# A change to a kernel

A Trainium2 kernel in raw Bass. Each change is traced through the code before it is run; then its result is given, and at the end why.

## The inputs

The reference program's inputs, by name, type and shape:

~~~text
x: float32 [64, 128, 256]
adj: float32 [64, 128, 128]
nodemask: float32 [64, 128]
L0_gnn_Wqk: float32 [256, 512]
L0_gnn_Wv: float32 [256, 256]
L1_gnn_W1: float32 [512, 256]
L1_gnn_b1: float32 [512]
L1_gnn_gamma: float32 [512]
L1_gnn_beta: float32 [512]
L1_gnn_W2: float32 [256, 512]
L1_gnn_b2: float32 [256]
~~~

## The kernel

This version passes the check below. Parts that the changes do not touch are left out, as marked.

~~~python
from contextlib import ExitStack
import concourse.bass as bass
from concourse import mybir
ALU = mybir.AluOpType
ACT = mybir.ActivationFunctionType
F32 = mybir.dt.float32
F32R = mybir.dt.float32r
AX_X = mybir.AxisListType.X
P = 128
EPS = 1e-5
class Group:
    def __init__(self, it, k):
        self.n = it * 2 + k
        self.half = it + k // 2
        self.par = k % 2
def wait(eng, sem, value):
    if isinstance(value, int) and value <= 0:
        return
    eng.wait_ge(sem, value)
def plain(eng, sem):
    eng.wait_ge(sem, 1)
def build_program(nc, x, adj, nodemask, Wqk, Wv, W1, b1, gamma, beta, W2, b2, out):
    B, N, D = x.shape
    DH = W1.shape[0]
    GR = 4
    NG = B // GR
    DC = D // P
    HC = DH // P
    GN = GR * N
    W2N = D + 2
    assert N == P and DC == 2 and HC == 4 and GN == 512 and NG % 2 == 0
    with ExitStack() as ctx:
        def sb(name, shape, dt=F32):
            return ctx.enter_context(nc.sbuf_tensor(name, shape, dt))
        def sem(name):
            return ctx.enter_context(nc.semaphore(name))
        ident = sb("ident", [P, P])
        neg_half = sb("neg_half", [P, GR])
        ones_mean = sb("ones_mean", [P, P])
        b2_rows = sb("b2_rows", [P, D])
        cbeta = sb("cbeta", [P, D])
        vec_rows = sb("vec_rows", [3 * HC, P])
        vec_cols = sb("vec_cols", [P, 3 * HC])
        m_hi, m_lo = sb("m_hi", [P, DC, D], F32R), sb("m_lo", [P, DC, D], F32R)
        wv_hi, wv_lo = sb("wv_hi", [P, DC, D], F32R), sb("wv_lo", [P, DC, D], F32R)
        w1_hi, w1_lo = sb("w1_hi", [P, DC, DH], F32R), sb("w1_lo", [P, DC, DH], F32R)
        w2_hi, w2_lo = sb("w2_hi", [P, HC, W2N], F32R), sb("w2_lo", [P, HC, W2N], F32R)
# ... lines 48 to 52 left out
        xt = sb("xt", [P, DC, GN])
        xt_hi, xt_lo = sb("xt_hi", [P, DC, GN], F32R), sb("xt_lo", [P, DC, GN], F32R)
# ... lines 55 to 107 left out
        wqk_raw = sb("wqk_raw", [P, DC, 2 * D])
        wv_raw = sb("wv_raw", [P, DC, D])
        w1_raw = sb("w1_raw", [P, HC, D])
        w2_raw = sb("w2_raw", [P, DC, DH])
        wq_t = h[:, 0, :].rearrange("p (a d) -> p a d", a=DC)
        wk_t = h[:, 1, :].rearrange("p (a d) -> p a d", a=DC)
        w2_t = sq[:, 0:2, :].rearrange("p a (b d) -> p (a b) d", d=D)
        w2_g = sq[:, 2:4, :].rearrange("p a (b d) -> p (a b) d", d=D)
        w2_c = h[:, 2:4, :].rearrange("p a (b d) -> p (a b) d", d=D)
        beta_rows = xt[:, 0, :].rearrange("p (a d) -> p a d", a=HC)
        ps = ctx.enter_context(nc.psum_tensor("ps", [P, 8, 512], F32))
        X_T, A_T, SMALL = (0, 2), 3, 2
        ps_xt = ps[:, 0:2, :]
# ... lines 121 to 124 left out
        W_BANK = (4, 5, 6, 7)
        ps_c2 = ps[:, 6:8, :].rearrange("p a (b d) -> p (a b) d", d=D)
        s = {name: sem(name) for name in """
            w_loaded ident_zero ident_ready consts_ready setup_tr setup_copied m_done m_hi_ready m_lo_ready
            vec_ready w2g_ready cb_done w2c_ready setup_act setup_dve
            xt_done at_done t_done s_done pt_done v_done wt_done pcol_done g_done z_done w1_done w2_done qt_done c2_done
            xt_ready xt_hi_ready xt_lo_ready tt_ready am_ready w_ready wrow_ready wmax_ready wbias_ready e_ready
            einv_ready prow_ready pcol_ready
# ... lines 133 to 138 left out
        loaded = [sem("loaded_even"), sem("loaded_odd")]
        stored = [sem("stored_even"), sem("stored_odd")]
        LOADS = 5
        block = ctx.enter_context(nc.Block())
        @block.sync
        def _(sp):
            def load(g):
                rows = bass.ds(g.n * GR, GR)
                sp.dma_start(x_in[:, g.par], x[rows].rearrange("b n d -> n b d")).then_inc(loaded[g.par], 16)
                sp.dma_start(a_in[:, g.par], adj[rows].rearrange("b n e -> n b e")).then_inc(loaded[g.par], 16)
                sp.dma_start(edge_in[:, g.par], adj[rows, 0, :].partition_broadcast(P)).then_inc(loaded[g.par], 16)
                sp.dma_start(mask_in[:, g.par], nodemask[rows].partition_broadcast(P)).then_inc(loaded[g.par], 16)
                sp.dma_start(mrow_in[:, g.par], nodemask[rows]).then_inc(loaded[g.par], 16)
            def load_over(old, new):
                wait(sp, s["mv1_ready"], old.n + 1)
                wait(sp, s["he_ready"], old.n + 1)
                load(new)
            def store(g):
                plain(sp, s["w_loaded"])
                sp.wait_ge(s["y_ready"], g.n * GR + GR)
                sp.dma_start(out[bass.ds(g.n * GR, GR)].rearrange("b n d -> n b d"), y[:, g.par]).then_inc(
                    stored[g.par], 16)
            load(Group(0, 0))
            sp.dma_start(wqk_raw[:], Wqk.rearrange("(c p) a -> p c a", p=P)).then_inc(s["w_loaded"], 16)
            sp.dma_start(wv_raw[:], Wv.rearrange("(c p) a -> p c a", p=P)).then_inc(s["w_loaded"], 16)
            sp.dma_start(w1_raw[:], W1.rearrange("(c p) a -> p c a", p=P)).then_inc(s["w_loaded"], 16)
            sp.dma_start(w2_raw[:], W2.rearrange("(c p) a -> p c a", p=P)).then_inc(s["w_loaded"], 16)
            for i, v in enumerate((b1, gamma, beta)):
                sp.dma_start(vec_rows[i * HC:(i + 1) * HC], v.rearrange("(c p) -> c p", p=P)).then_inc(
                    s["w_loaded"], 16)
            sp.dma_start(b2_rows[:], b2.partition_broadcast(P)).then_inc(s["w_loaded"], 16)
            load(Group(0, 1))
            for k in range(2):
                load_over(Group(0, k), Group(0, k + 2))
            with sp.Fori(1, NG // 2 - 1) as it:
                for k in range(2):
                    store(Group(it - 1, k))
                    load_over(Group(it, k), Group(it, k + 2))
            for k in range(NG - 4, NG):
                store(Group(0, k))
            for par in range(2):
                sp.wait_ge(stored[par], 16 * (NG // 2))
        @block.tensor
        def _(pe):
            def split_product(o, w, m, first, last):
                for j, (a, b) in enumerate(((1, 0), (0, 1), (0, 0))):
                    mm = nc.tensor.matmul(o, w[a], m[b], start=first and j == 0, stop=last and j == 2)
                return mm
            def setup():
                pe.wait_ge(s["w_loaded"], 16 * 8)
                pe.wait_ge(s["ident_ready"], 1)
                nc.tensor.transpose(ps[:, 7, 0:3 * HC], vec_rows[:], ident[0:3 * HC, 0:3 * HC]).then_inc(
                    s["setup_tr"], 1)
                for part in range(2):
                    for a in range(DC):
                        for c in range(DC):
                            mm = nc.tensor.transpose(ps[:, part, a * D + c * P:a * D + (c + 1) * P],
                                                     wqk_raw[:, c, part * D + a * P:part * D + (a + 1) * P], ident[:])
                    mm.then_inc(s["setup_tr"], 1)
                for c in range(DC):
                    for hc in range(HC):
                        mm = nc.tensor.transpose(ps[:, 3 + c, hc * P:(hc + 1) * P],
                                                 w1_raw[:, hc, c * P:(c + 1) * P], ident[:])
                mm.then_inc(s["setup_tr"], 1)
                for hc in range(HC):
                    for c in range(DC):
                        off = (hc % 2) * D + c * P
                        mm = nc.tensor.transpose(ps[:, 5 + hc // 2, off:off + P],
                                                 w2_raw[:, c, hc * P:(hc + 1) * P], ident[:])
                mm.then_inc(s["setup_tr"], 1)
                pe.wait_ge(s["setup_copied"], 2)
                for c in range(DC):
                    for a in range(DC):
                        mm = nc.tensor.matmul(ps[:, 2, c * D:(c + 1) * D], wq_t[:, a, c * P:(c + 1) * P],
                                              wk_t[:, a, :], start=a == 0, stop=a == DC - 1)
                mm.then_inc(s["m_done"], 1)
                pe.wait_ge(s["w2g_ready"], 2)
                pe.wait_ge(s["consts_ready"], 1)
                for hc in range(HC):
                    nc.tensor.matmul(ps[:, 7, 0:D], ones_mean[:], w2_g[:, hc, :], start=hc == 0, stop=hc == HC - 1)
                for hc in range(HC):
                    mm = nc.tensor.matmul(ps[:, 7, D:2 * D], beta_rows[:, hc, :], w2_t[:, hc, :],
                                          start=hc == 0, stop=hc == HC - 1)
                mm.then_inc(s["cb_done"], 1)
            def transpose_inputs(m):
                pe.wait_ge(loaded[m.par], 16 * LOADS * (m.half + 1))
                wait(pe, s["r1_ready"], m.n * GR)
                for c in range(DC):
                    for k in range(GR):
                        mm = nc.tensor.transpose(ps_xt[:, c, k * N:(k + 1) * N],
                                                 x_in[:, m.par, k, c * P:(c + 1) * P], ident[:])
                mm.then_inc(s["xt_done"], 1)
            def transpose_adj(m):
                wait(pe, s["ssq_ready"], m.n - 1)
                for k in range(GR):
                    mm = nc.tensor.transpose(ps_at[:, k, :], a_in[:, m.par, k, :], ident[:])
                mm.then_inc(s["at_done"], 1)
            def t_product(n):
                pe.wait_ge(s["xt_lo_ready"], n.n + 1)
                for co in range(DC):
                    for c in range(DC):
                        mm = split_product(ps_xt[:, co, :],
                                           (m_hi[:, c, co * P:(co + 1) * P], m_lo[:, c, co * P:(co + 1) * P]),
                                           (xt_hi[:, c, :], xt_lo[:, c, :]), c == 0, c == DC - 1)
                mm.then_inc(s["t_done"], 1)
            def s_product(n):
                pe.wait_ge(s["tt_ready"], n.n + 1)
                pe.wait_ge(s["xt_ready"], n.n + 1)
                for k in range(GR):
                    for c in range(DC):
                        mm = nc.tensor.matmul(ps_s[:, k, :], tt[:, c, k * N:(k + 1) * N], xt[:, c, k * N:(k + 1) * N],
                                              start=c == 0, stop=c == DC - 1)
                mm.then_inc(s["s_done"], 1)
            def p_transposes(n):
                pe.wait_ge(s["pn_ready"], n.n + 1)
                pe.wait_ge(s["ht_ready"], n.n + 1)
                for k in range(GR):
                    mm = nc.tensor.transpose(ps_at[:, k, :], pn[:, k, :], ident[:])
                mm.then_inc(s["pt_done"], 1)
            def v_product(n, ks):
                for k in ks:
                    for c in range(DC):
                        mm = split_product(ps_v[:, k, :], (xt_hi[:, c, k * N:(k + 1) * N],
                                                           xt_lo[:, c, k * N:(k + 1) * N]),
                                           (wv_hi[:, c, :], wv_lo[:, c, :]), c == 0, c == DC - 1)
                    mm.then_inc(s["v_done"], 1)
            def w_transpose(n):
                pe.wait_ge(s["w_ready"], n.n * GR + GR)
                nc.tensor.transpose(ps[0:GR, 2, 0:N], w_col[:], ident[:]).then_inc(s["wt_done"], 1)
            def p_transpose(n):
                plain(pe, s["ident_ready"])
                pe.wait_ge(s["prow_ready"], n.n + 1)
                nc.tensor.transpose(ps[:, 2, N:N + GR], p_row[:], ident[0:GR, 0:GR]).then_inc(s["pcol_done"], 1)
            def g_product(n):
                pe.wait_ge(s["rr_ready"], n.n + 1)
                pe.wait_ge(s["pcol_ready"], n.n + 1)
                for k in range(GR):
                    mm = nc.tensor.matmul(ps_s[:, k, :], ht[:, k, :], rr[:, k, :], start=True, stop=True)
                mm.then_inc(s["g_done"], 1)
# ... lines 278 to 308 left out
            def q_transposes(g):
                pe.wait_ge(s["q_ready"], g.n + 1)
                for k in range(GR):
                    mm = nc.tensor.transpose(ps_at[:, k, :], q[:, k * N:(k + 1) * N], ident[:])
                mm.then_inc(s["qt_done"], 1)
            def c2_product(g):
                for k in range(GR):
                    pe.wait_ge(s["u_ready"], g.n * GR + k + 1)
                    mm = nc.tensor.matmul(ps_c2[:, k, :], gp[:, g.par, k, :], u[:, k, :], start=True, stop=True)
                mm.then_inc(s["c2_done"], 1)
            def step(g, n, m, last):
                if g:
                    z_product(g)
                if n:
                    t_product(n)
                if last:
                    c2_product(last)
                if g:
                    w1_product(g)
                if n:
                    s_product(n)
                    p_transposes(n)
                    v_product(n, (0, 1))
                    w_transpose(n)
                    v_product(n, (2, 3))
                if g:
                    w2_product(g, 0)
                if n:
                    p_transpose(n)
                if g:
                    w2_product(g, 1)
                    w2_product(g, 2)
                    if n:
                        pe.wait_ge(s["rr_ready"], n.n + 1)
                    else:
                        pe.wait_ge(s["ssq_ready"], g.n)
                    q_transposes(g)
                    w2_product(g, 3)
                if m:
                    transpose_inputs(m)
                if n:
                    g_product(n)
                if m:
                    transpose_adj(m)
            setup()
            pe.wait_ge(s["setup_act"], 1)
            pe.wait_ge(s["setup_dve"], 1)
            transpose_inputs(Group(0, 0))
            transpose_adj(Group(0, 0))
            step(None, Group(0, 0), Group(0, 1), None)
            step(Group(0, 0), Group(0, 1), Group(0, 2), None)
            step(Group(0, 1), Group(0, 2), Group(0, 3), Group(0, 0))
            with pe.Fori(1, NG // 2 - 1) as it:
# ... lines 362 to 365 left out
            c2_product(Group(0, NG - 1))
        @block.scalar
        def _(act):
            def setup():
                act.wait_ge(s["setup_tr"], 2)
                nc.scalar.copy(wq_t, ps[:, 0, :].rearrange("p (a d) -> p a d", a=DC)).then_inc(s["setup_copied"], 1)
                act.wait_ge(s["w_loaded"], 16 * 8)
                nc.scalar.copy(wv_hi[:], wv_raw[:]).then_inc(s["m_hi_ready"], 1)
                act.wait_ge(s["setup_tr"], 4)
                nc.scalar.copy(w1_hi[:], ps[:, 3:5, :]).then_inc(s["m_hi_ready"], 1)
                act.wait_ge(s["m_done"], 1)
                nc.scalar.copy(m_hi[:], ps[:, 2, :].rearrange("p (a d) -> p a d", a=DC)).then_inc(s["m_hi_ready"], 1)
                act.wait_ge(s["cb_done"], 1)
                act.wait_ge(s["w2c_ready"], 1)
                nc.scalar.copy(cbeta[:], ps[:, 7, D:2 * D]).then_inc(s["m_hi_ready"], 1)
                nc.scalar.copy(w2_hi[:, :, 0:D], w2_c).then_inc(s["setup_act"], 1)
            def zt_high(g):
                act.wait_ge(s["z_done"], g.n + 1)
                nc.scalar.copy(zt_hi[:], ps_zt).then_inc(s["zt_hi_ready"], 1)
            def t_copy(n):
                act.wait_ge(s["t_done"], n.n + 1)
                nc.scalar.copy(tt[:], ps_xt).then_inc(s["tt_ready"], 1)
            def hidden(g):
                for hc in range(HC):
                    act.wait_ge(s["w1_done"], g.n * HC + hc + 1)
                    if hc == 0:
                        wait(act, s["h_lo_ready"], g.n * HC)
                    nc.scalar.activation(h[:, hc, :], ps[:, W_BANK[hc], :], ACT.Relu,
                                         bias=vec_cols[:, hc:hc + 1]).then_inc(s["h_ready"], 1)
                    act.wait_ge(s["h_ready"], g.n * HC + hc + 1)
                    nc.scalar.copy(h_hi[:, hc, :], h[:, hc, :]).then_inc(s["h_hi_ready"], 1)
                wait(act, s["q1_ready"], g.n)
                nc.scalar.activation(sq[:], h[:], ACT.Square).then_inc(s["sq_ready"], 1)
            def final_norm(g):
                act.wait_ge(s["nmr_ready"], g.n + 1)
                wait(act, stored[g.par], 16 * g.half)
                for k in range(GR):
                    nc.scalar.activation(y[:, g.par, k, :], f[:, k, :], ACT.Identity, bias=nmr[:, k:k + 1],
                                         scale=rstd2[:, k:k + 1]).then_inc(s["y_ready"], 1)
            def softmax_exp(n):
                act.wait_ge(s["wbias_ready"], n.n + 1)
                nc.scalar.activation(e_row[:], w_row[:], ACT.Exp, bias=w_bias[:], scale=1.0 / 16.0,
                                     accum_out=e_sum[:]).then_inc(s["e_ready"], 1)
            def u_copy(g):
                for k in range(GR):
                    act.wait_ge(s["w2_done"], g.n * GR + k + 1)
                    if k == 0:
                        wait(act, s["u_ready"], g.n * GR)
                    nc.scalar.copy(u0[:, k, :], ps[:, W_BANK[k], 0:W2N]).then_inc(s["u0_ready"], 1)
            def g_copy(n):
                act.wait_ge(s["g_done"], n.n + 1)
                wait(act, s["c2_done"], n.n - 1)
                nc.scalar.copy(gp[:, n.par], ps_s).then_inc(s["gp_ready"], 1)
            def xt_copy(m):
                act.wait_ge(s["xt_done"], m.n + 1)
                nc.scalar.copy(xt[:], ps_xt).then_inc(s["xt_ready"], 1)
            def xt_high(m):
                act.wait_ge(s["xt_ready"], m.n + 1)
                nc.scalar.copy(xt_hi[:], xt[:]).then_inc(s["xt_hi_ready"], 1)
            def step(g, n, m, last):
                if g:
                    zt_high(g)
                if n:
                    t_copy(n)
                if g:
                    hidden(g)
                if n:
                    softmax_exp(n)
                if last:
                    final_norm(last)
                if g:
                    u_copy(g)
                if m:
                    xt_copy(m)
                if n:
                    g_copy(n)
                if m:
                    xt_high(m)
            setup()
            xt_copy(Group(0, 0))
            xt_high(Group(0, 0))
            step(None, Group(0, 0), Group(0, 1), None)
            step(Group(0, 0), Group(0, 1), Group(0, 2), None)
            step(Group(0, 1), Group(0, 2), Group(0, 3), Group(0, 0))
            with act.Fori(1, NG // 2 - 1) as it:
# ... lines 451 to 455 left out
        @block.vector
        def _(dve):
            V = nc.vector
            def setup():
                dve.wait_ge(s["setup_tr"], 1)
                V.tensor_copy(vec_cols[:], ps[:, 7, 0:3 * HC]).then_inc(s["vec_ready"], 1)
                dve.wait_ge(s["setup_tr"], 3)
                V.tensor_copy(wk_t, ps[:, 1, :].rearrange("p (a d) -> p a d", a=DC)).then_inc(s["setup_copied"], 1)
                dve.wait_ge(s["setup_tr"], 5)
                dve.wait_ge(s["vec_ready"], 1)
                dve.wait_ge(s["consts_ready"], 1)
                V.tensor_copy(w2_t, ps[:, 5:7, :].rearrange("p a (b d) -> p (a b) d", d=D)).then_inc(s["w2g_ready"], 1)
                for hc in range(HC):
                    V.tensor_scalar(beta_rows[:, hc, :], ones_mean[:], vec_cols[:, 2 * HC + hc:2 * HC + hc + 1],
                                    float(DH), ALU.mult, ALU.mult)
                for hc in range(HC):
                    off = (hc % 2) * D
                    ins = V.tensor_scalar(w2_g[:, hc, :], ps[:, 5 + hc // 2, off:off + D],
                                          vec_cols[:, HC + hc:HC + hc + 1], None, ALU.mult)
                ins.then_inc(s["w2g_ready"], 1)
                dve.wait_ge(s["m_hi_ready"], 2)
                V.tensor_tensor(wv_lo[:], wv_raw[:], wv_hi[:].bitcast(F32), ALU.subtract)
                V.tensor_tensor(w1_lo[:], ps[:, 3:5, :], w1_hi[:].bitcast(F32), ALU.subtract)
                dve.wait_ge(s["m_hi_ready"], 3)
                V.tensor_tensor(m_lo[:], ps[:, 2, :].rearrange("p (a d) -> p a d", a=DC), m_hi[:].bitcast(F32),
                                ALU.subtract)
                dve.wait_ge(s["cb_done"], 1)
                dve.wait_ge(s["w2g_ready"], 2)
                V.tensor_tensor(w2_c, w2_g, ps[:, 7, 0:D].unsqueeze(1).to_broadcast([P, HC, D]),
                                ALU.subtract).then_inc(s["w2c_ready"], 1)
                dve.wait_ge(s["setup_act"], 1)
                dve.wait_ge(s["w2c_ready"], 1)
                V.tensor_tensor(w2_lo[:, :, 0:D], w2_c, w2_hi[:, :, 0:D].bitcast(F32),
                                ALU.subtract).then_inc(s["setup_dve"], 1)
            def xt_low(m):
                dve.wait_ge(s["xt_hi_ready"], m.n + 1)
                V.tensor_tensor(xt_lo[:], xt[:], xt_hi[:].bitcast(F32), ALU.subtract).then_inc(s["xt_lo_ready"], 1)
            def final_stats(g):
                dve.wait_ge(s["c2_done"], g.n + 1)
                dve.wait_ge(s["base_ready"], g.n + 1)
# ... lines 496 to 498 left out
                for k in range(GR):
                    ins = V.bn_stats(st2[:, k, :], f[:, k, :])
                ins.then_inc(s["st2_ready"], 1)
                plain(dve, s["vec_ready"])
                dve.wait_ge(s["st2_ready"], g.n + 1)
                for k in range(GR):
                    ins = V.bn_aggr(mv2[:, k, :], st2[:, k, :])
                ins.then_inc(s["mv2_ready"], 1)
                dve.wait_ge(s["mv2_ready"], g.n + 1)
                V.tensor_scalar(ve2[:], mv2[:, :, 1], EPS, None, ALU.add).then_inc(s["ve2_ready"], 1)
            def final_bias(g):
                dve.wait_ge(s["rstd2_ready"], g.n + 1)
                V.scalar_tensor_tensor(out=nmr[:], in0=mv2[:, :, 0], scalar=-1.0, in1=rstd2[:], op0=ALU.mult,
                                       op1=ALU.mult).then_inc(s["nmr_ready"], 1)
            def zt_low(g):
                dve.wait_ge(s["zt_hi_ready"], g.n + 1)
                V.tensor_tensor(zt_lo[:], ps_zt, zt_hi[:].bitcast(F32), ALU.subtract).then_inc(s["zt_lo_ready"], 1)
            def incidence(n):
                dve.wait_ge(loaded[n.par], 16 * LOADS * (n.half + 1))
                wait(dve, s["pn_ready"], n.n)
                V.tensor_scalar(hn[:], a_in[:, n.par], 0.0, None, ALU.not_equal).then_inc(s["hn_ready"], 1)
                dve.wait_ge(s["at_done"], n.n + 1)
                wait(dve, s["g_done"], n.n)
                V.tensor_scalar(ht[:], ps_at, 0.0, None, ALU.not_equal).then_inc(s["ht_ready"], 1)
                dve.wait_ge(s["ht_ready"], n.n + 1)
                V.tensor_reduce(cnt[:], ht[:], AX_X, ALU.add).then_inc(s["cnt_ready"], 1)
                dve.wait_ge(s["cnt_ready"], n.n + 1)
                V.tensor_scalar(cnt1[:], cnt[:], 1.0, None, ALU.max).then_inc(s["cnt1_ready"], 1)
                dve.wait_ge(s["cnt1_ready"], n.n + 1)
                V.reciprocal(be[:], cnt1[:]).then_inc(s["be_ready"], 1)
# ... lines 529 to 543 left out
            def dots(n):
                dve.wait_ge(s["am_ready"], n.n + 1)
                dve.wait_ge(s["s_done"], n.n + 1)
                for k in range(GR):
                    V.tensor_tensor_reduce(dot_junk[:, k, :], ps_s[:, k, :], am[:, k, :], 1.0, 0.0, ALU.mult, ALU.add,
                                           w_col[:, k:k + 1]).then_inc(s["w_ready"], 1)
            def r_scale(n):
                dve.wait_ge(s["pt_done"], n.n + 1)
                dve.wait_ge(s["be_ready"], n.n + 1)
                V.tensor_tensor(rr[:], ps_at, be[:].unsqueeze(2).to_broadcast([P, GR, N]),
                                ALU.mult).then_inc(s["rr_ready"], 1)
            def softmax_max(n):
                dve.wait_ge(s["wt_done"], n.n + 1)
                V.tensor_tensor(w_row[:], ps[0:GR, 2, 0:N], mrow_in[:, n.par], ALU.mult).then_inc(s["wrow_ready"], 1)
                dve.wait_ge(s["wrow_ready"], n.n + 1)
                V.tensor_reduce(w_max[:], w_row[:], AX_X, ALU.max).then_inc(s["wmax_ready"], 1)
                dve.wait_ge(s["wmax_ready"], n.n + 1)
                V.tensor_scalar(w_bias[:], w_max[:], -1.0 / 16.0, None, ALU.mult).then_inc(s["wbias_ready"], 1)
            def softmax_scale(n):
                dve.wait_ge(s["e_ready"], n.n + 1)
                V.reciprocal(e_inv[:], e_sum[:]).then_inc(s["einv_ready"], 1)
                dve.wait_ge(s["einv_ready"], n.n + 1)
                V.tensor_scalar(p_row[:], e_row[:], e_inv[:], None, ALU.mult).then_inc(s["prow_ready"], 1)
# ... lines 567 to 575 left out
            def x1_stats(n):
                for k in range(GR):
                    dve.wait_ge(s["r1_ready"], n.n * GR + k + 1)
                    V.bn_stats(st1[:, k, :], r1[:, k, :]).then_inc(s["st1_ready"], 1)
# ... lines 580 to 587 left out
            def x1_apply(n):
                dve.wait_ge(s["rstd1_ready"], n.n + 1)
                wait(dve, s["base_ready"], n.n - 1)
                for k in range(GR):
                    V.tensor_scalar(x1[:, n.par, k, :], r1[:, k, :], mv1[:, k, 0:1], rstd1[:, k:k + 1],
                                    ALU.subtract, ALU.mult).then_inc(s["x1_ready"], 1)
# ... lines 594 to 605 left out
            def u_rows(g):
                dve.wait_ge(s["rs_ready"], g.n + 1)
                wait(dve, s["c2_done"], g.n)
                for k in range(GR):
                    V.scalar_tensor_tensor(out=u[:, k, :], in0=u0[:, k, 0:D], scalar=rs[:, k:k + 1], in1=cbeta[:],
                                           op0=ALU.mult, op1=ALU.add).then_inc(s["u_ready"], 1)
            def step(g, n, m, last):
                if g:
                    zt_low(g)
                if n:
                    incidence(n)
                if last:
                    final_stats(last)
                if g:
                    hidden_low(g, 0)
                if n:
                    degrees(n)
                if g:
                    for hc in range(1, HC):
                        hidden_low(g, hc)
                if last:
                    final_bias(last)
                if n:
                    dots(n)
                    r_scale(n)
                    softmax_max(n)
                    softmax_scale(n)
                    residual(n)
                    x1_stats(n)
                    x1_aggregate(n)
                if g:
                    square_sums(g)
                if n:
                    x1_apply(n)
                if g:
                    hidden_stats(g)
                if m:
                    xt_low(m)
                if g:
                    u_rows(g)
            setup()
            xt_low(Group(0, 0))
            step(None, Group(0, 0), Group(0, 1), None)
            step(Group(0, 0), Group(0, 1), Group(0, 2), None)
            step(Group(0, 1), Group(0, 2), Group(0, 3), Group(0, 0))
            with dve.Fori(1, NG // 2 - 1) as it:
# ... lines 652 to 658 left out
        def _(pool):
            Q = nc.gpsimd
            def setup():
                Q.memset(ident[:], 0.0).then_inc(s["ident_zero"], 1)
                pool.wait_ge(s["ident_zero"], 1)
                Q.affine_select(out=ident[:], in_=ident[:], compare_op=ALU.not_equal, fill=1.0, base=0,
                                pattern=[[-1, P]], channel_multiplier=1).then_inc(s["ident_ready"], 1)
                Q.memset(neg_half[:], -0.5)
                Q.memset(w2_hi[:, :, D:W2N].bitcast(F32), 1.0 / DH)
                Q.memset(w2_lo[:, :, D:W2N].bitcast(F32), 0.0)
                Q.memset(ones_mean[:], 1.0 / DH).then_inc(s["consts_ready"], 1)
                pool.wait_ge(s["consts_ready"], 1)
            def masked_adj(n):
                pool.wait_ge(loaded[n.par], 16 * LOADS * (n.half + 1))
                wait(pool, s["w_ready"], n.n * GR)
                Q.tensor_tensor(am[:], a_in[:, n.par], mask_in[:, n.par], ALU.mult).then_inc(s["am_ready"], 1)
            def base_rows(g):
                pool.wait_ge(s["x1_ready"], g.n * GR + GR)
                Q.tensor_tensor(base0[:], x1[:, g.par], b2_rows[:].unsqueeze(1).to_broadcast([P, GR, D]),
                                ALU.add).then_inc(s["base0_ready"], 1)
                pool.wait_ge(s["base0_ready"], g.n + 1)
                wait(pool, s["f_ready"], g.n)
                Q.tensor_tensor(base[:], base0[:], x1[:, g.par], ALU.add).then_inc(s["base_ready"], 1)
            def final_rstd(g):
                pool.wait_ge(s["ve2_ready"], g.n + 1)
                wait(pool, s["y_ready"], g.n * GR)
                Q.tensor_tensor(rstd2[:], ve2[:], neg_half[:], ALU.pow).then_inc(s["rstd2_ready"], 1)
            def edge_weights(n):
                pool.wait_ge(s["hn_ready"], n.n + 1)
                wait(pool, s["deg_ready"], n.n)
                Q.tensor_tensor(he[:], hn[:], edge_in[:, n.par], ALU.mult).then_inc(s["he_ready"], 1)
            def scaled_incidence(n):
                pool.wait_ge(s["dn_ready"], n.n + 1)
                wait(pool, s["pt_done"], n.n)
                Q.tensor_tensor(pn[:], hn[:], dn[:].unsqueeze(2).to_broadcast([P, GR, N]),
                                ALU.mult).then_inc(s["pn_ready"], 1)
            def square_blocks(g):
                pool.wait_ge(s["sq_ready"], g.n + 1)
                Q.tensor_tensor(q1[:], sq[:, 0:2, :], sq[:, 2:4, :], ALU.add).then_inc(s["q1_ready"], 1)
                pool.wait_ge(s["q1_ready"], g.n + 1)
                wait(pool, s["qt_done"], g.n)
                Q.tensor_tensor(q[:], q1[:, 0, :], q1[:, 1, :], ALU.add).then_inc(s["q_ready"], 1)
            def hidden_rstd(g):
                pool.wait_ge(s["hve_ready"], g.n + 1)
                wait(pool, s["u_ready"], g.n * GR)
                Q.tensor_tensor(rs[:], hve[:], neg_half[:], ALU.pow).then_inc(s["rs_ready"], 1)
            def x1_rstd(n):
                pool.wait_ge(s["ve1_ready"], n.n + 1)
                Q.tensor_tensor(rstd1[:], ve1[:], neg_half[:], ALU.pow).then_inc(s["rstd1_ready"], 1)
            def step(g, n, last):
                if n:
                    masked_adj(n)
                    edge_weights(n)
                    scaled_incidence(n)
                if last:
                    final_rstd(last)
                if g:
                    base_rows(g)
                    square_blocks(g)
                if n:
                    x1_rstd(n)
                if g:
                    hidden_rstd(g)
            setup()
            pool.wait_ge(s["w_loaded"], 16 * 8)
            step(None, Group(0, 0), None)
            step(Group(0, 0), Group(0, 1), None)
            step(Group(0, 1), Group(0, 2), Group(0, 0))
            with pool.Fori(1, NG // 2 - 1) as it:
                for k in range(2):
# ... lines 729 to 732 left out
_INS = ['x', 'adj', 'nodemask', 'L0_gnn_Wqk', 'L0_gnn_Wv', 'L1_gnn_W1', 'L1_gnn_b1', 'L1_gnn_gamma', 'L1_gnn_beta',
        'L1_gnn_W2', 'L1_gnn_b2']
def kernel(**inputs):
# ... lines 736 to 741 left out
    for name in _INS:
        a = _np.ascontiguousarray(inputs[name])
        arrays[f"in_{name}"] = a
        args.append(nc.dram_tensor(f"in_{name}", a.shape, _mybir.dt.from_np(a.dtype), kind="ExternalInput").ap())
    shape = inputs['x'].shape
    args.append(nc.dram_tensor("out_x", shape, _mybir.dt.float32, kind="ExternalOutput").ap())
# ... lines 748 to 751 left out
~~~

## The check

Each version is built for the chip and then run in the instruction-level simulator with its race detector on. The run must end, and the outputs must be finite and agree with the reference within bounds. A version can fail by a data race, a semaphore race, a deadlock, NaN or inf, wrong values, a read of memory that it has not written, or a refusal by the build. The simulator fills memory that was never written with NaN and refuses most reads of bytes that still belong to an earlier tile.

## Change 1, to the kernel above

~~~diff
--- before.py
+++ after.py
@@ -114,7 +114,7 @@
         w2_t = sq[:, 0:2, :].rearrange("p a (b d) -> p (a b) d", d=D)
         w2_g = sq[:, 2:4, :].rearrange("p a (b d) -> p (a b) d", d=D)
         w2_c = h[:, 2:4, :].rearrange("p a (b d) -> p (a b) d", d=D)
-        beta_rows = xt[:, 0, :].rearrange("p (a d) -> p a d", a=HC)
+        beta_rows = f[:, 0:2, :].rearrange("p a (b d) -> p (a b) d", d=P)
         ps = ctx.enter_context(nc.psum_tensor("ps", [P, 8, 512], F32))
         X_T, A_T, SMALL = (0, 2), 3, 2
         ps_xt = ps[:, 0:2, :]
@@ -125,8 +125,9 @@
         W_BANK = (4, 5, 6, 7)
         ps_c2 = ps[:, 6:8, :].rearrange("p a (b d) -> p (a b) d", d=D)
         s = {name: sem(name) for name in """
-            w_loaded ident_zero ident_ready consts_ready setup_tr setup_copied m_done m_hi_ready m_lo_ready
-            vec_ready w2g_ready cb_done w2c_ready setup_act setup_dve
+            wqk_loaded wv_loaded w12_loaded ident_zero ident_ready consts_ready setup_tr setup_copied m_done
+            m_hi_ready m_lo_ready wv_hi_ready wv_lo_ready w1_hi_ready w1_lo_ready w2_hi_ready w2_lo_ready
+            vec_ready w2t_ready w2g_ready cb_done w2c_ready cbeta_ready
             xt_done at_done t_done s_done pt_done v_done wt_done pcol_done g_done z_done w1_done w2_done qt_done c2_done
             xt_ready xt_hi_ready xt_lo_ready tt_ready am_ready w_ready wrow_ready wmax_ready wbias_ready e_ready
             einv_ready prow_ready pcol_ready
@@ -154,19 +155,11 @@
                 wait(sp, s["he_ready"], old.n + 1)
                 load(new)
             def store(g):
-                plain(sp, s["w_loaded"])
+                plain(sp, loaded[0])
                 sp.wait_ge(s["y_ready"], g.n * GR + GR)
                 sp.dma_start(out[bass.ds(g.n * GR, GR)].rearrange("b n d -> n b d"), y[:, g.par]).then_inc(
                     stored[g.par], 16)
             load(Group(0, 0))
-            sp.dma_start(wqk_raw[:], Wqk.rearrange("(c p) a -> p c a", p=P)).then_inc(s["w_loaded"], 16)
-            sp.dma_start(wv_raw[:], Wv.rearrange("(c p) a -> p c a", p=P)).then_inc(s["w_loaded"], 16)
-            sp.dma_start(w1_raw[:], W1.rearrange("(c p) a -> p c a", p=P)).then_inc(s["w_loaded"], 16)
-            sp.dma_start(w2_raw[:], W2.rearrange("(c p) a -> p c a", p=P)).then_inc(s["w_loaded"], 16)
-            for i, v in enumerate((b1, gamma, beta)):
-                sp.dma_start(vec_rows[i * HC:(i + 1) * HC], v.rearrange("(c p) -> c p", p=P)).then_inc(
-                    s["w_loaded"], 16)
-            sp.dma_start(b2_rows[:], b2.partition_broadcast(P)).then_inc(s["w_loaded"], 16)
             load(Group(0, 1))
             for k in range(2):
                 load_over(Group(0, k), Group(0, k + 2))
@@ -184,40 +177,48 @@
                 for j, (a, b) in enumerate(((1, 0), (0, 1), (0, 0))):
                     mm = nc.tensor.matmul(o, w[a], m[b], start=first and j == 0, stop=last and j == 2)
                 return mm
-            def setup():
-                pe.wait_ge(s["w_loaded"], 16 * 8)
+            def wqk_transposes():
                 pe.wait_ge(s["ident_ready"], 1)
-                nc.tensor.transpose(ps[:, 7, 0:3 * HC], vec_rows[:], ident[0:3 * HC, 0:3 * HC]).then_inc(
-                    s["setup_tr"], 1)
+                pe.wait_ge(s["wqk_loaded"], 16)
                 for part in range(2):
                     for a in range(DC):
                         for c in range(DC):
-                            mm = nc.tensor.transpose(ps[:, part, a * D + c * P:a * D + (c + 1) * P],
+                            mm = nc.tensor.transpose(ps[:, 4 + part, a * D + c * P:a * D + (c + 1) * P],
                                                      wqk_raw[:, c, part * D + a * P:part * D + (a + 1) * P], ident[:])
                     mm.then_inc(s["setup_tr"], 1)
+            def m_product():
+                pe.wait_ge(s["setup_copied"], 2)
+                for c in range(DC):
+                    for a in range(DC):
+                        mm = nc.tensor.matmul(ps[:, 6, c * D:(c + 1) * D], wq_t[:, a, c * P:(c + 1) * P],
+                                              wk_t[:, a, :], start=a == 0, stop=a == DC - 1)
+                mm.then_inc(s["m_done"], 1)
+            def w1_transposes():
+                pe.wait_ge(s["w12_loaded"], 16 * 6)
+                nc.tensor.transpose(ps[:, 7, 0:3 * HC], vec_rows[:], ident[0:3 * HC, 0:3 * HC]).then_inc(
+                    s["setup_tr"], 1)
                 for c in range(DC):
                     for hc in range(HC):
-                        mm = nc.tensor.transpose(ps[:, 3 + c, hc * P:(hc + 1) * P],
+                        mm = nc.tensor.transpose(ps[:, 4 + c, hc * P:(hc + 1) * P],
                                                  w1_raw[:, hc, c * P:(c + 1) * P], ident[:])
                 mm.then_inc(s["setup_tr"], 1)
+            def w2_transposes():
+                pe.wait_ge(s["vec_ready"], 1)
                 for hc in range(HC):
                     for c in range(DC):
                         off = (hc % 2) * D + c * P
-                        mm = nc.tensor.transpose(ps[:, 5 + hc // 2, off:off + P],
+                        mm = nc.tensor.transpose(ps[:, 6 + hc // 2, off:off + P],
                                                  w2_raw[:, c, hc * P:(hc + 1) * P], ident[:])
                 mm.then_inc(s["setup_tr"], 1)
-                pe.wait_ge(s["setup_copied"], 2)
-                for c in range(DC):
-                    for a in range(DC):
-                        mm = nc.tensor.matmul(ps[:, 2, c * D:(c + 1) * D], wq_t[:, a, c * P:(c + 1) * P],
-                                              wk_t[:, a, :], start=a == 0, stop=a == DC - 1)
-                mm.then_inc(s["m_done"], 1)
-                pe.wait_ge(s["w2g_ready"], 2)
+            def w2_constants():
+                pe.wait_ge(s["w1_lo_ready"], 1)
+                pe.wait_ge(s["w2t_ready"], 1)
+                pe.wait_ge(s["w2g_ready"], 1)
                 pe.wait_ge(s["consts_ready"], 1)
                 for hc in range(HC):
-                    nc.tensor.matmul(ps[:, 7, 0:D], ones_mean[:], w2_g[:, hc, :], start=hc == 0, stop=hc == HC - 1)
+                    nc.tensor.matmul(ps[:, 4, 0:D], ones_mean[:], w2_g[:, hc, :], start=hc == 0, stop=hc == HC - 1)
                 for hc in range(HC):
-                    mm = nc.tensor.matmul(ps[:, 7, D:2 * D], beta_rows[:, hc, :], w2_t[:, hc, :],
+                    mm = nc.tensor.matmul(ps[:, 5, 0:D], beta_rows[:, hc, :], w2_t[:, hc, :],
                                           start=hc == 0, stop=hc == HC - 1)
                 mm.then_inc(s["cb_done"], 1)
             def transpose_inputs(m):
@@ -227,23 +228,23 @@
                     for k in range(GR):
                         mm = nc.tensor.transpose(ps_xt[:, c, k * N:(k + 1) * N],
                                                  x_in[:, m.par, k, c * P:(c + 1) * P], ident[:])
-                mm.then_inc(s["xt_done"], 1)
+                    mm.then_inc(s["xt_done"], 1)
             def transpose_adj(m):
                 wait(pe, s["ssq_ready"], m.n - 1)
                 for k in range(GR):
                     mm = nc.tensor.transpose(ps_at[:, k, :], a_in[:, m.par, k, :], ident[:])
                 mm.then_inc(s["at_done"], 1)
             def t_product(n):
-                pe.wait_ge(s["xt_lo_ready"], n.n + 1)
-                for co in range(DC):
-                    for c in range(DC):
+                for c in range(DC):
+                    pe.wait_ge(s["xt_lo_ready"], n.n * DC + c + 1)
+                    for co in range(DC):
                         mm = split_product(ps_xt[:, co, :],
                                            (m_hi[:, c, co * P:(co + 1) * P], m_lo[:, c, co * P:(co + 1) * P]),
                                            (xt_hi[:, c, :], xt_lo[:, c, :]), c == 0, c == DC - 1)
                 mm.then_inc(s["t_done"], 1)
             def s_product(n):
                 pe.wait_ge(s["tt_ready"], n.n + 1)
-                pe.wait_ge(s["xt_ready"], n.n + 1)
+                pe.wait_ge(s["xt_ready"], n.n * DC + DC)
                 for k in range(GR):
                     for c in range(DC):
                         mm = nc.tensor.matmul(ps_s[:, k, :], tt[:, c, k * N:(k + 1) * N], xt[:, c, k * N:(k + 1) * N],
@@ -344,18 +345,32 @@
                         pe.wait_ge(s["ssq_ready"], g.n)
                     q_transposes(g)
                     w2_product(g, 3)
+                if n:
+                    g_product(n)
                 if m:
                     transpose_inputs(m)
-                if n:
-                    g_product(n)
-                if m:
                     transpose_adj(m)
-            setup()
-            pe.wait_ge(s["setup_act"], 1)
-            pe.wait_ge(s["setup_dve"], 1)
-            transpose_inputs(Group(0, 0))
-            transpose_adj(Group(0, 0))
-            step(None, Group(0, 0), Group(0, 1), None)
+            first = Group(0, 0)
+            wqk_transposes()
+            transpose_inputs(first)
+            transpose_adj(first)
+            m_product()
+            pe.wait_ge(s["m_lo_ready"], 1)
+            t_product(first)
+            w1_transposes()
+            s_product(first)
+            w2_transposes()
+            p_transposes(first)
+            pe.wait_ge(s["wv_lo_ready"], 1)
+            v_product(first, (0, 1))
+            w_transpose(first)
+            v_product(first, (2, 3))
+            w2_constants()
+            p_transpose(first)
+            g_product(first)
+            transpose_inputs(Group(0, 1))
+            transpose_adj(Group(0, 1))
+            pe.wait_ge(s["w2_lo_ready"], 1)
             step(Group(0, 0), Group(0, 1), Group(0, 2), None)
             step(Group(0, 1), Group(0, 2), Group(0, 3), Group(0, 0))
             with pe.Fori(1, NG // 2 - 1) as it:
@@ -366,19 +381,6 @@
             c2_product(Group(0, NG - 1))
         @block.scalar
         def _(act):
-            def setup():
-                act.wait_ge(s["setup_tr"], 2)
-                nc.scalar.copy(wq_t, ps[:, 0, :].rearrange("p (a d) -> p a d", a=DC)).then_inc(s["setup_copied"], 1)
-                act.wait_ge(s["w_loaded"], 16 * 8)
-                nc.scalar.copy(wv_hi[:], wv_raw[:]).then_inc(s["m_hi_ready"], 1)
-                act.wait_ge(s["setup_tr"], 4)
-                nc.scalar.copy(w1_hi[:], ps[:, 3:5, :]).then_inc(s["m_hi_ready"], 1)
-                act.wait_ge(s["m_done"], 1)
-                nc.scalar.copy(m_hi[:], ps[:, 2, :].rearrange("p (a d) -> p a d", a=DC)).then_inc(s["m_hi_ready"], 1)
-                act.wait_ge(s["cb_done"], 1)
-                act.wait_ge(s["w2c_ready"], 1)
-                nc.scalar.copy(cbeta[:], ps[:, 7, D:2 * D]).then_inc(s["m_hi_ready"], 1)
-                nc.scalar.copy(w2_hi[:, :, 0:D], w2_c).then_inc(s["setup_act"], 1)
             def zt_high(g):
                 act.wait_ge(s["z_done"], g.n + 1)
                 nc.scalar.copy(zt_hi[:], ps_zt).then_inc(s["zt_hi_ready"], 1)
@@ -417,11 +419,11 @@
                 wait(act, s["c2_done"], n.n - 1)
                 nc.scalar.copy(gp[:, n.par], ps_s).then_inc(s["gp_ready"], 1)
             def xt_copy(m):
-                act.wait_ge(s["xt_done"], m.n + 1)
-                nc.scalar.copy(xt[:], ps_xt).then_inc(s["xt_ready"], 1)
-            def xt_high(m):
-                act.wait_ge(s["xt_ready"], m.n + 1)
-                nc.scalar.copy(xt_hi[:], xt[:]).then_inc(s["xt_hi_ready"], 1)
+                for c in range(DC):
+                    act.wait_ge(s["xt_done"], m.n * DC + c + 1)
+                    nc.scalar.copy(xt[:, c, :], ps_xt[:, c, :]).then_inc(s["xt_ready"], 1)
+                    act.wait_ge(s["xt_ready"], m.n * DC + c + 1)
+                    nc.scalar.copy(xt_hi[:, c, :], xt[:, c, :]).then_inc(s["xt_hi_ready"], 1)
             def step(g, n, m, last):
                 if g:
                     zt_high(g)
@@ -435,16 +437,37 @@
                     final_norm(last)
                 if g:
                     u_copy(g)
+                if n:
+                    g_copy(n)
                 if m:
                     xt_copy(m)
-                if n:
-                    g_copy(n)
-                if m:
-                    xt_high(m)
-            setup()
-            xt_copy(Group(0, 0))
-            xt_high(Group(0, 0))
-            step(None, Group(0, 0), Group(0, 1), None)
+            act.dma_start(wqk_raw[:], Wqk.rearrange("(c p) a -> p c a", p=P)).then_inc(s["wqk_loaded"], 16)
+            act.dma_start(wv_raw[:], Wv.rearrange("(c p) a -> p c a", p=P)).then_inc(s["wv_loaded"], 16)
+            for i, v in enumerate((b1, gamma, beta)):
+                act.dma_start(vec_rows[i * HC:(i + 1) * HC], v.rearrange("(c p) -> c p", p=P)).then_inc(
+                    s["w12_loaded"], 16)
+            act.dma_start(w1_raw[:], W1.rearrange("(c p) a -> p c a", p=P)).then_inc(s["w12_loaded"], 16)
+            act.dma_start(w2_raw[:], W2.rearrange("(c p) a -> p c a", p=P)).then_inc(s["w12_loaded"], 16)
+            act.dma_start(b2_rows[:], b2.partition_broadcast(P)).then_inc(s["w12_loaded"], 16)
+            first = Group(0, 0)
+            act.wait_ge(s["setup_tr"], 1)
+            nc.scalar.copy(wq_t, ps[:, 4, :].rearrange("p (a d) -> p a d", a=DC)).then_inc(s["setup_copied"], 1)
+            xt_copy(first)
+            act.wait_ge(s["m_done"], 1)
+            nc.scalar.copy(m_hi[:], ps[:, 6, :].rearrange("p (a d) -> p a d", a=DC)).then_inc(s["m_hi_ready"], 1)
+            act.wait_ge(s["wv_loaded"], 16)
+            nc.scalar.copy(wv_hi[:], wv_raw[:]).then_inc(s["wv_hi_ready"], 1)
+            t_copy(first)
+            act.wait_ge(s["setup_tr"], 4)
+            nc.scalar.copy(w1_hi[:], ps[:, 4:6, :]).then_inc(s["w1_hi_ready"], 1)
+            softmax_exp(first)
+            act.wait_ge(s["cb_done"], 1)
+            nc.scalar.copy(cbeta[:], ps[:, 5, 0:D]).then_inc(s["cbeta_ready"], 1)
+            g_copy(first)
+            xt_copy(Group(0, 1))
+            act.wait_ge(s["consts_ready"], 1)
+            act.wait_ge(s["w2c_ready"], 1)
+            nc.scalar.copy(w2_hi[:, :, 0:D], w2_c).then_inc(s["w2_hi_ready"], 1)
             step(Group(0, 0), Group(0, 1), Group(0, 2), None)
             step(Group(0, 1), Group(0, 2), Group(0, 3), Group(0, 0))
             with act.Fori(1, NG // 2 - 1) as it:
@@ -456,40 +479,41 @@
         @block.vector
         def _(dve):
             V = nc.vector
-            def setup():
-                dve.wait_ge(s["setup_tr"], 1)
-                V.tensor_copy(vec_cols[:], ps[:, 7, 0:3 * HC]).then_inc(s["vec_ready"], 1)
-                dve.wait_ge(s["setup_tr"], 3)
-                V.tensor_copy(wk_t, ps[:, 1, :].rearrange("p (a d) -> p a d", a=DC)).then_inc(s["setup_copied"], 1)
+            def wv_low():
+                dve.wait_ge(s["wv_hi_ready"], 1)
+                V.tensor_tensor(wv_lo[:], wv_raw[:], wv_hi[:].bitcast(F32), ALU.subtract).then_inc(s["wv_lo_ready"], 1)
+            def w1_low():
+                dve.wait_ge(s["w1_hi_ready"], 1)
+                V.tensor_tensor(w1_lo[:], ps[:, 4:6, :], w1_hi[:].bitcast(F32), ALU.subtract).then_inc(
+                    s["w1_lo_ready"], 1)
+            def w2_copies():
                 dve.wait_ge(s["setup_tr"], 5)
                 dve.wait_ge(s["vec_ready"], 1)
                 dve.wait_ge(s["consts_ready"], 1)
-                V.tensor_copy(w2_t, ps[:, 5:7, :].rearrange("p a (b d) -> p (a b) d", d=D)).then_inc(s["w2g_ready"], 1)
                 for hc in range(HC):
                     V.tensor_scalar(beta_rows[:, hc, :], ones_mean[:], vec_cols[:, 2 * HC + hc:2 * HC + hc + 1],
                                     float(DH), ALU.mult, ALU.mult)
+                V.tensor_copy(w2_t, ps[:, 6:8, :].rearrange("p a (b d) -> p (a b) d", d=D)).then_inc(s["w2t_ready"], 1)
                 for hc in range(HC):
                     off = (hc % 2) * D
-                    ins = V.tensor_scalar(w2_g[:, hc, :], ps[:, 5 + hc // 2, off:off + D],
+                    ins = V.tensor_scalar(w2_g[:, hc, :], ps[:, 6 + hc // 2, off:off + D],
                                           vec_cols[:, HC + hc:HC + hc + 1], None, ALU.mult)
                 ins.then_inc(s["w2g_ready"], 1)
-                dve.wait_ge(s["m_hi_ready"], 2)
-                V.tensor_tensor(wv_lo[:], wv_raw[:], wv_hi[:].bitcast(F32), ALU.subtract)
-                V.tensor_tensor(w1_lo[:], ps[:, 3:5, :], w1_hi[:].bitcast(F32), ALU.subtract)
-                dve.wait_ge(s["m_hi_ready"], 3)
-                V.tensor_tensor(m_lo[:], ps[:, 2, :].rearrange("p (a d) -> p a d", a=DC), m_hi[:].bitcast(F32),
-                                ALU.subtract)
+            def w2_centred():
                 dve.wait_ge(s["cb_done"], 1)
-                dve.wait_ge(s["w2g_ready"], 2)
-                V.tensor_tensor(w2_c, w2_g, ps[:, 7, 0:D].unsqueeze(1).to_broadcast([P, HC, D]),
+                dve.wait_ge(s["w2g_ready"], 1)
+                V.tensor_tensor(w2_c, w2_g, ps[:, 4, 0:D].unsqueeze(1).to_broadcast([P, HC, D]),
                                 ALU.subtract).then_inc(s["w2c_ready"], 1)
-                dve.wait_ge(s["setup_act"], 1)
+            def w2_low():
+                dve.wait_ge(s["w2_hi_ready"], 1)
                 dve.wait_ge(s["w2c_ready"], 1)
                 V.tensor_tensor(w2_lo[:, :, 0:D], w2_c, w2_hi[:, :, 0:D].bitcast(F32),
-                                ALU.subtract).then_inc(s["setup_dve"], 1)
+                                ALU.subtract).then_inc(s["w2_lo_ready"], 1)
             def xt_low(m):
-                dve.wait_ge(s["xt_hi_ready"], m.n + 1)
-                V.tensor_tensor(xt_lo[:], xt[:], xt_hi[:].bitcast(F32), ALU.subtract).then_inc(s["xt_lo_ready"], 1)
+                for c in range(DC):
+                    dve.wait_ge(s["xt_hi_ready"], m.n * DC + c + 1)
+                    V.tensor_tensor(xt_lo[:, c, :], xt[:, c, :], xt_hi[:, c, :].bitcast(F32),
+                                    ALU.subtract).then_inc(s["xt_lo_ready"], 1)
             def final_stats(g):
                 dve.wait_ge(s["c2_done"], g.n + 1)
                 dve.wait_ge(s["base_ready"], g.n + 1)
@@ -643,9 +667,32 @@
                     xt_low(m)
                 if g:
                     u_rows(g)
-            setup()
-            xt_low(Group(0, 0))
-            step(None, Group(0, 0), Group(0, 1), None)
+            first = Group(0, 0)
+            dve.wait_ge(s["setup_tr"], 2)
+            V.tensor_copy(wk_t, ps[:, 5, :].rearrange("p (a d) -> p a d", a=DC)).then_inc(s["setup_copied"], 1)
+            xt_low(first)
+            dve.wait_ge(s["m_hi_ready"], 1)
+            V.tensor_tensor(m_lo[:], ps[:, 6, :].rearrange("p (a d) -> p a d", a=DC), m_hi[:].bitcast(F32),
+                            ALU.subtract).then_inc(s["m_lo_ready"], 1)
+            incidence(first)
+            wv_low()
+            dve.wait_ge(s["setup_tr"], 3)
+            V.tensor_copy(vec_cols[:], ps[:, 7, 0:3 * HC]).then_inc(s["vec_ready"], 1)
+            degrees(first)
+            w1_low()
+            dots(first)
+            r_scale(first)
+            softmax_max(first)
+            w2_copies()
+            softmax_scale(first)
+            residual(first)
+            x1_stats(first)
+            x1_aggregate(first)
+            w2_centred()
+            x1_apply(first)
+            xt_low(Group(0, 1))
+            w2_low()
+            dve.wait_ge(s["cbeta_ready"], 1)
             step(Group(0, 0), Group(0, 1), Group(0, 2), None)
             step(Group(0, 1), Group(0, 2), Group(0, 3), Group(0, 0))
             with dve.Fori(1, NG // 2 - 1) as it:
@@ -713,15 +760,15 @@
                 if last:
                     final_rstd(last)
                 if g:
+                    square_blocks(g)
+                if n:
+                    x1_rstd(n)
+                if g:
+                    hidden_rstd(g)
                     base_rows(g)
-                    square_blocks(g)
-                if n:
-                    x1_rstd(n)
-                if g:
-                    hidden_rstd(g)
             setup()
-            pool.wait_ge(s["w_loaded"], 16 * 8)
             step(None, Group(0, 0), None)
+            pool.wait_ge(s["w12_loaded"], 16 * 6)
             step(Group(0, 0), Group(0, 1), None)
             step(Group(0, 1), Group(0, 2), Group(0, 0))
             with pool.Fori(1, NG // 2 - 1) as it:
~~~

### Trace

1. The diff, hunk by hunk.
 - `beta_rows` moves from `xt` to `f[:, 0:2, :]`.
 - `w_loaded` becomes `wqk_loaded`, `wv_loaded` and `w12_loaded`. New semaphores cover each weight half.
 - SP loses the weight DMAs. `store` now does `plain(sp, loaded[0])`.
 - PE setup splits into `wqk_transposes` (banks 4, 5), `m_product` (bank 6), `w1_transposes` (banks 7, 4, 5), `w2_transposes` (banks 6, 7) and `w2_constants` (banks 4, 5).
 - `transpose_inputs` increments `xt_done` once per c. `t_product` has c outermost with a wait per c. `s_product` waits for `xt_ready` at `n.n * DC + DC`.
 - PE `step` puts `g_product` before the transposes. Group 0 is written out by hand.
 - ACT issues the weight DMAs. `xt_copy` copies and rounds per c, and `g_copy` precedes it.
 - DVE setup is cut up among group 0's work. `xt_low` runs per c.
 - Pool moves `base_rows` to the end of `step`, and its weight wait after the first step.

2. Does the new view `beta_rows` fit, and is `f` free? `f` is used as `f[:, k, :]` with GR rows. Two rows of 256 split into 4 x 128, which matches `beta_rows[:, hc, :]`. The writer is DVE's `w2_copies`. PE reads after `w2t_ready`, which is incremented by a later DVE instruction. The next printed user of `f` is `final_stats(last)` in the second `step` call; DVE has waited for `cb_done` before that. This closes by `w2_centred`'s `dve.wait_ge(s["cb_done"], 1)`.

3. Weight DMA counts. `w12_loaded` gets 3 vectors, W1, W2 and b2: 6 x 16 = 96, and both waits ask for `16 * 6`. Each of the other two has one DMA and a wait for 16. The Trainium skill's DMA page says only the full count means that the data landed, and these waits ask for full counts. `plain(sp, loaded[0])` asks for only 1, but `load_over(Group(0, 0), ...)` has by then waited for `he_ready`, which follows Pool's wait for loaded[0] >= 80. The value 1 is already past.

4. `setup_tr` values: wq 1, wk 2, vectors 3, W1 4, W2 5. ACT waits 1 (bank 4) and 4 (banks 4:6). DVE waits 2 (bank 5), 3 (bank 7) and 5 (banks 6:8). Each matches its bank.

5. Bank reuse in group 0.
 - Banks 4, 5 are rewritten by W1 after `setup_copied` reaches 2.
 - Bank 6 is rewritten by W2 after `m_lo_ready`, which follows both reads of bank 6.
 - Bank 7 follows `vec_ready`.
 - Banks 4, 5 are rewritten by `w2_constants` after `w1_lo_ready`.
 - Step 1 starts after `w2_lo_ready`. That follows `w2_hi_ready`, hence ACT's earlier `cbeta` copy, and `w2c_ready`.
 All have a wait.

6. Can group 0's order deadlock?
 - DVE's `xt_low(first)` needs ACT's `xt_copy(first)`, which needs only PE transposes.
 - `m_product` needs both copies. ACT's `m_hi` then enables `m_lo`, then `t_product(first)`.
 - DVE's wait for `setup_tr` 3 is met after `t_product`. `w2_transposes` needs `vec_ready`, which is next on DVE.
 - `dots`, `w_transpose`, `softmax_max` and `w2_copies` follow in that order. From DVE, `w2_constants` needs only items before `softmax_scale`, and ACT's `softmax_exp` precedes its `cb_done` wait.
 - The printed waits form no cycle. `degrees`, `residual` and `x1_aggregate` are partly left out.

7. Pool's moved `base_rows(g)` waits for `x1_ready` from the preceding step and for `f_ready` of the group before, from DVE's early `final_stats(last)`. `x1_apply(n)` asks only for `base_ready` >= n-1, so for group n-2, done one step earlier. No cycle; the move only delays.

8. Per-chunk counts: `xt_done`, `xt_ready`, `xt_hi_ready` and `xt_lo_ready` each rise by 2 per group. For group 0 the values are 1, 2; for group 1, 3, 4; for group 2, 5, 6. In the loop `m.n * DC + c + 1` follows the same count.

9. Is PSUM still protected by the split wait in `t_product`? It now reads
 `pe.wait_ge(s["xt_lo_ready"], n.n * DC + c + 1)` and then `for co in range(DC)`, writing `ps_xt[:, co, :]`. At c = 0 the loop writes co = 0 (bank 0) and co = 1 (bank 1). Bank 1 also holds chunk c = 1 of the transposed input, which ACT reads by `nc.scalar.copy(xt[:, c, :], ps_xt[:, c, :])` at c = 1.
 The value 2n+1 follows `xt_hi_ready` 2n+1, thus ACT's copy and rounding of chunk 0 only. ACT's copy of chunk 1 comes later in ACT's queue. The wait says nothing about it.

10. Does another wait close that for group 0? PE waits `m_lo_ready` before `t_product(first)`. DVE does `m_lo` after all of `xt_low(first)`, whose second trip needs `xt_hi_ready` 2, after ACT's chunk-1 copy. Ordered. For group 1, PE waits `w2_lo_ready`, and DVE runs `w2_low` after `xt_low(Group(0, 1))`. Ordered too.

11. Group 2. In `step(Group(0, 0), Group(0, 1), Group(0, 2), None)` PE ends with `transpose_inputs(2)` and `transpose_adj(2)`, which waits `ssq_ready` 1. The next step on PE is `z_product(1)`, then `t_product(2)` with a wait for `xt_lo_ready` 5. ACT's order is `u_copy(0)`, `g_copy(1)`, chunk 0 of group 2, chunk 1 of group 2.
 A wait of `z_product(1)` would help only if its producer follows ACT's chunk-1 copy. Its lines are partly left out. Its evident products, `gp` of group 1 (`gp_ready`) and `x1` of group 1 (`x1_ready`), are both made before that copy: `g_copy(n)` now precedes `xt_copy(m)`, and `x1_apply(n)` precedes `xt_low(m)`. Nothing printed orders the two accesses of bank 1.

12. What can happen: with `xt_lo_ready` at 5, PE runs three matmuls into bank 0 and then three into bank 1, while ACT may still be in or before `ps_xt[:, 1, :]`. The first bank-1 matmul has `start=True`, so it overwrites. The PSUM page of the Trainium skill says a TensorE write and a ScalarE read of one bank and quadrant at once are a collision that the hardware does not arbitrate, and asks for a semaphore. The same holds in every loop trip and in later groups. The old code's single wait on the whole `xt_lo` ordered it.

13. Other reuse of `xt`, `xt_hi` and `xt_lo`: their last PE readers, `s_product(n)` and `v_product(n)`, precede `transpose_inputs(m)`, and matmuls complete in order, so `xt_done` covers them. DVE's `xt_low(n)` reads are covered through the c = 1 wait in `t_product`. `hidden` writes `h` only after `w2_lo_ready`, through PE.

14. Weighing: the counts, the group 0 order and the weight buffers close. The split wait leaves PE's c = 0, co = 1 write of bank 1 unordered with ACT's chunk-1 read from group 2 on. The remaining doubt is an unseen wait in `z_product`. The forecast is a data race on PSUM bank 1.

Verdict before the run: it fails with a data race (chance of passing: 10 in 100).

### Result

The version failed with a data race.

~~~text
PsumBankConflict: PSUM bank conflict (core 0): PE WRITE(ps) and the earlier Activation READ(ps) both use PSUM bank 1, partitions 0-31, and nothing orders them: the earlier instruction is Activation instruction #45 and engine PE is only synchronized with Activation instructions through #44.
Prior Instruction I-1517 : ACT TensorCopy wait:S[xt_done]>=6 out=[dt.float32@xt_set+512:[[1024, 128], [1, 512]]] in=[dt.float32@ps_set+512:[[4096, 128], [1, 512]]]  update:S[xt_ready]++1
Current Instruction I-514 :  PE Matmult out=[dt.float32@ps_set+512:[[4096, 128], [1, 512]]] in=[dt.float32r@xt_hi_set:[[1024, 128], [1, 512]], dt.float32r@m_lo_set+128:[[512, 128], [1, 128]]] start_tensor_calc=True stop_tensor_calc=False tile_size=(128, 128) tile_position=(0, 0) 
~~~

## Trying a fix

Steps 9, 11 and 12 found this. The `xt_done>=6` read is group 2's chunk-1 copy, Activation #45; PE's `start` matmul into `ps_set+512` is c = 0, co = 1, synchronized only through #44, chunk 0's rounding. PE must also wait for `xt_ready` 6.

~~~diff
--- before.py
+++ after.py
@@ -236,4 +236,5 @@
                 mm.then_inc(s["at_done"], 1)
             def t_product(n):
+                pe.wait_ge(s["xt_ready"], n.n * DC + DC)
                 for c in range(DC):
                     pe.wait_ge(s["xt_lo_ready"], n.n * DC + c + 1)
~~~

Count 2n+2 arrives only after ACT has read both banks, so every write in `t_product` follows both copies; rounding and subtraction stay per chunk. `s_product` already waits for this count. ACT's copies need only PE's earlier transposes, so no cycle appears, and the next `xt_ready` increments follow later PE work. What remains is a fault hidden behind this one, in the reordered `g_product` or `base_rows` or in left-out lines. Chance of passing: 88 in 100.

The patched version passed the check.

The run confirms that the added wait removes the reported conflict and that no second fault shows in the simulator; the patched version was not run on a chip. The patch cures the fault. It gives up the overlap of chunk 0's products with chunk 1's copy; bank 0's first three products need no such wait, so it could stand before `co` = 1 at `c` = 0. The forecast's "need only PE's earlier transposes" is false: `g_copy(n)` stands ahead of them on ACT and waits for `g_done`.

## Why change 1 failed

The PSUM page of the Trainium skill decides the case: a TensorE write and a ScalarE read of one bank and quadrant at once raise a collision on a chip and can corrupt the read. A late copy would also read overwritten data. Before the change `xt_high` followed the whole `xt_copy`, and one `xt_lo_ready` at `n.n + 1` covered both chunks, so every product came after both banks had been read.

The trace in hindsight. The verdict before the run was right. Step 9 decided it, with step 11 giving group 2 as the first exposed group.

Step 11 is false in "are both made before that copy": only `gp_ready` is, through ACT's own order. `x1_apply(1)` precedes `xt_low(2)` on DVE, which leaves it unordered with ACT's chunk-1 copy. The needed fact, that neither follows that copy, still holds.

Step 11 guessed at `z_product`; the message settles that nothing in it orders the pair. Step 12's claim for every loop trip rests on left-out lines. Steps 5 and 6 leaned on unseen bank views and partly hidden functions; the patched version keeps those lines and passed.

To carry over. When a whole-tile wait is split per input chunk and the consumer writes every output bank on its first chunk, check that each PSUM bank it overwrites has been fully read, not only that the chunk's operands are ready.
